# A change to a kernel

A Trainium2 kernel in raw Bass. Each change is traced through the code before it is run; then its result is given, and at the end why.

## The inputs

From the reference program:

~~~python
kernel_name = 'mk_lm_tower_d1_tok_ids768_r4_e3adf7'
~~~

The reference program's inputs, by name, type and shape:

~~~text
x: int32 [32, 128]
itok_BS_0_4999: int32 [32, 128]
mask_BS_i0_1: int32 [32, 128]
pos_BS: int32 [32, 128]
L0_tok_word_table: float32 [30522, 192]
L0_tok_domain_table: float32 [1250, 128]
L0_tok_pos_table: float32 [128, 192]
L0_tok_type_table: float32 [2, 192]
L0_tok_proj_w: float32 [192, 128]
L0_tok_proj_b: float32 [192]
L0_tok_ln_gamma: float32 [192]
L0_tok_ln_beta: float32 [192]
L0_attn_Wqr: float32 [192, 192]
L0_attn_Wqi: float32 [192, 192]
L0_attn_Wkr: float32 [192, 192]
L0_attn_Wki: float32 [192, 192]
L0_attn_Wv: float32 [192, 192]
L0_ffn_ln1_w: float32 [192]
L0_ffn_ln1_b: float32 [192]
L0_ffn_ln2_w: float32 [192]
L0_ffn_ln2_b: float32 [192]
L0_ffn_attn_qkv_w: float32 [192, 576]
L0_ffn_attn_qkv_b: float32 [576]
L0_ffn_attn_proj_w: float32 [192, 192]
L0_ffn_attn_proj_b: float32 [192]
L0_ffn_w_g: float32 [192, 8]
L0_ffn_exp_fc_w: float32 [8, 192, 768]
L0_ffn_exp_fc_b: float32 [8, 1, 768]
L0_ffn_exp_proj_w: float32 [8, 768, 192]
L0_ffn_exp_proj_b: float32 [8, 1, 192]
~~~

## The kernel

This version passes the check below. Parts that the changes do not touch are left out, as marked.

~~~python
from contextlib import ExitStack
import concourse.bass as bass
from concourse import mybir
F32 = mybir.dt.float32
F32R = mybir.dt.float32r
BF16 = mybir.dt.bfloat16
I32 = mybir.dt.int32
U32 = mybir.dt.uint32
ALU = mybir.AluOpType
ACT = mybir.ActivationFunctionType
AX = mybir.AxisListType
SEQS, SEQ, HID = 32, 128, 192
REST = HID - 128
TOKENS = SEQS * SEQ
HEADS, HEAD_DIM = 12, 16
GROUP = 4
GROUPS = SEQS // GROUP
BLOCKS = 3
JOBS = GROUP * BLOCKS
EXPERTS, TOPK, FF = 8, 2, 768
FF_CHUNKS = FF // 128
CAP = (TOPK * 5 * TOKENS) // (4 * EXPERTS)
CAP += CAP % 2
SLOTS = EXPERTS * CAP
# ... lines 25 to 29 left out
RING = 3
# ... lines 31 to 35 left out
def back_fills_causal(slot):
# ... lines 37 to 41 left out
    fills += [("logits", 0)] if slot == 19 else []
    fills += [("logitsT", 0)] if slot == 20 else []
    return fills
def projections(slot, count):
    return [("proj", k) for k in range(count) if max(0, k - 2) == slot]
# ... lines 47 to 56 left out
class Phase:
    def __init__(self, sem, name, front, back, prep, values_per_fill):
# ... lines 59 to 70 left out
        self.step = {}
        self.sem, self.name = sem, name
    def named(self, what):
        if what not in self.step:
            self.step[what] = self.sem(f"{self.name}_{what}")
        return self.step[what]
class Turn:
    def __init__(self, first, front=None, back=None, prep=None, loops=1):
        self.front, self.back, self.prep, self.first = front, back, prep, first
        self.by_slot = [[(role, f) for role, some in (("front", front), ("back", back), ("prep", prep)) if some
                         for f in {"front": some[0].front, "back": some[0].back,
                                   "prep": some[0].prep}[role](slot)]
# ... lines 83 to 86 left out
        self.end = first + self.fills * loops
    def place(self, k, g):
        n = self.first + k
        return n % RING, n // RING + ((g - 1) * (self.fills // RING) if self.loops > 1 else 0)
    def groups(self, g):
        return [some and (some[0], g + some[1]) for some in (self.front, self.back, self.prep)]
    def schedule(self, g):
        shift = {"front": 0, "back": 1, "prep": -1}
        roles = {"front": self.front, "back": self.back, "prep": self.prep}
        by_slot = [[(roles[role][0], g + roles[role][1] + shift[role], f) for role, f in fills]
                   for fills in self.by_slot]
        flat = [f for fills in self.by_slot for _, f in fills]
        places = {f: self.place(k, g) for k, f in enumerate(flat)}
        places["input"] = self.place(-1, g)
        return by_slot, places
def tower_kernel(nc, ids, kinds, word_table, domain_table, pos_table, kind_rows, domain_w, mag_qk, mag_v,
                 causal_qk, causal_qk_b, causal_v, ln_cols, rows, out_w, gate_w, fc_w, fc_b, pj_w, pj_b, out):
    ctx = ExitStack()
    with ctx:
# ... lines 106 to 109 left out
        def sem(name):
            return ctx.enter_context(nc.semaphore(name))
        token_in = nc.dram_tensor("token_in", [TOKENS, 256], F32, kind="Internal").ap()
        token_out = nc.dram_tensor("token_out", [TOPK * TOKENS, HID], F32, kind="Internal").ap()
# ... lines 114 to 116 left out
        resid = sb("resid", [128, SEQS, HID])
        xin = sb("xin", [128, SEQS, HID])
        logits = sb("logits", [128, SEQS, EXPERTS])
        ident = sb("ident", [128, 128])
        causal = sb("causal", [128, 128])
        zeros = sb("zeros", [128, HID])
# ... lines 123 to 130 left out
        xn = sb("xn", [128, GROUP, 256])
# ... lines 132 to 147 left out
        id_all = sb("id_all", [128, 3, SEQS], I32)
# ... lines 149 to 176 left out
        number = work[:, 3840:3968]
        below = sb("below", [128, 128], BF16)
        ones_b = sb("ones_b", [128, 128], BF16)
        one_f = sb("one_f", [128, TOPK * SEQS])
        token_no = work[:, 1472:1536]
        scratch = work[:, 0:1536].rearrange("p (a n) -> p a n", n=256)
        best = scratch[:, 0, :].rearrange("p (t e) -> p t e", e=8)
        best_at = scratch[:, 1, :].bitcast(U32).rearrange("p (t e) -> p t e", e=8)
        choice = sb("choice", [128, TOPK, SEQS])
        hot = scratch[:, 2, :].bitcast(BF16).rearrange("p (t e) -> p t e", e=EXPERTS)
        rank_e = work[:, 768:1280].rearrange("p (t e) -> p t e", e=EXPERTS)
        rank = sb("rank", [128, TOPK, SEQS])
        keep = sb("keep", [128, TOPK, SEQS])
        slot_f = work[:, 1280:1472].rearrange("p (a n) -> p a n", a=3)
        at_i = scratch[:, 0, :].bitcast(I32).rearrange("p (a n) -> p a n", a=4)
        at_f = scratch[:, 1, :].rearrange("p (a n) -> p a n", a=4)
        LOW, HIGH = 128, SLOTS // 128
        PAIRS_AT_ONCE, HOT_RING = 4, 3
        low_hot = q_hi[:, :, :, :].rearrange("p b s k -> p (b s k)").rearrange(
            "p (r c n) -> p r c n", r=HOT_RING, c=PAIRS_AT_ONCE)
# ... lines 197 to 202 stand in the diff
        weight = sb("weight", [128, TOPK, SEQS])
        gap = sb("gap", [128, 3, SEQS])
        fc_bias = sb("fc_bias", [128, EXPERTS, FF_CHUNKS])
        mag = Phase(sem, "mag", front_fills_magnitude, back_turns, prep_fills_embedding, 2)
        cau = Phase(sem, "cau", front_fills_causal, back_fills_causal, prep_fills, 1)
        ring_full = [sem(f"ring_full{i}") for i in range(RING)]
        ring_free = [sem(f"ring_free{i}") for i in range(RING)]
        last = GROUPS - 1
        lead = Turn(0, prep=(mag, 1))
        mag_first = Turn(lead.end, front=(mag, 0), prep=(mag, 1))
        mag_loop = Turn(mag_first.end, front=(mag, 0), back=(mag, -1), prep=(mag, 1), loops=GROUPS - 2)
        mag_last = Turn(mag_loop.end, front=(mag, 0), back=(mag, -1), prep=(cau, -last))
        bridge = Turn(mag_last.end, front=(cau, 0), back=(mag, last), prep=(cau, 1))
        cau_loop = Turn(bridge.end, front=(cau, 0), back=(cau, -1), prep=(cau, 1), loops=GROUPS - 2)
# ... lines 217 to 222 stand in the diff
        mag_w_loaded = sem("mag_w_loaded")
        mag_w_high = sem("mag_w_high")
        mag_w_split = sem("mag_w_split")
        cau_w_loaded = sem("cau_w_loaded")
        cau_w_high = sem("cau_w_high")
        cau_w_split = sem("cau_w_split")
        zero_filled = sem("zero_filled")
        id_copied = sem("id_copied")
        word_got = sem("word_got")
        dom_got = sem("dom_got")
        pos_got = sem("pos_got")
        gather_used = sem("gather_used")
        logits_ready = sem("logits_ready")
        z_ready = sem("z_ready")
        z_kept = sem("z_kept")
        z_used = sem("z_used")
        raw = probs[:, :, :, :].rearrange("p j h k -> p (j h k)")
        def raw_weights(m):
            place, n = (raw, 3 * 768) if m == 3 else (work, 2 * 768)
            return (place[:, 0:n].rearrange("p (c m n) -> p c m n", c=2, m=m),
                    place[:, n:n + 2 * HID].rearrange("p (c n) -> p c n", c=2))
        raw_fc = vals[:, :, :, :].rearrange("p s h d -> p (s h d)").rearrange("p (c n) -> p c n", c=2)
        fc_hi = k_hi[:, :, :, :, :].rearrange("p b s m k -> p (b s m k)").rearrange("p (u c n) -> p u c n", u=2, c=2)
        fc_lo = k_lo[:, :, :, :, :].rearrange("p b s m k -> p (b s m k)").rearrange("p (u c n) -> p u c n", u=2, c=2)
        pj_w_sb = work[:, 2 * FF:2 * FF + 2 * FF_CHUNKS * HID].rearrange("p (u c n) -> p u c n", u=2, c=FF_CHUNKS)
        pj_bias = got[:, 0:EXPERTS * HID].rearrange("p (e n) -> p e n", e=EXPERTS)
        slot_x = [square[:, i, :, :, :].rearrange("p h m k -> p h (m k)") for i in range(2)] + [xn[:, 0:2, :]]
        hidden = raw.rearrange("p (u f t) -> p u f t", u=2, f=FF_CHUNKS)
        OUT_RING = 5
        slot_y = z_t[:, :, :].rearrange("p c t -> p (c t)")[:, 0:OUT_RING * HID].rearrange(
            "p (t d) -> p t d", t=OUT_RING)
        TAKE_TILES, TAKE_RING = 4, 4
        taken = raw.rearrange("p (r k t d) -> p r k t d", r=TAKE_RING, k=TOPK, t=TAKE_TILES)
        ps_x = [ps_ring[:, 2, :], ps_ctx[:, :]]
        TURNS = [len(range(i, CAP_TILES // 2, 2)) for i in range(2)]
        def turn_place(e, m):
            return m % 2, e * TURNS[m % 2] + m // 2
        route = sem("route")
        hot_ready = sem("hot_ready")
# ... lines 262 to 267 stand in the diff
        map_ready = sem("map_ready")
        rows_stored = sem("rows_stored")
        number_made = sem("number_made")
        src_copied = sem("src_copied")
        dst_copied = sem("dst_copied")
        bias_loaded = sem("bias_loaded")
        raw_loaded = sem("raw_loaded")
        raw_split = sem("raw_split")
        fc_high = sem("fc_high")
        pj_loaded = [sem(f"pj_loaded{u}") for u in range(2)]
        pj_used = [sem(f"pj_used{u}") for u in range(2)]
        x_loaded = [sem(f"x_loaded{c}") for c in range(3)]
        x_turned = [sem(f"x_turned{c}") for c in range(3)]
        ex_turn_full = [sem(f"ex_turn_full{i}") for i in range(2)]
        ex_turn_free = [sem(f"ex_turn_free{i}") for i in range(2)]
        ex_whole = sem("ex_whole")
        ex_high = sem("ex_high")
        FC_RING = 3
        fc_full = [sem(f"fc_full{i}") for i in range(FC_RING)]
        gelu_done = [sem(f"gelu_done{i}") for i in range(FC_RING)]
        y_full = [sem(f"y_full{i}") for i in range(2)]
        y_free = [sem(f"y_free{i}") for i in range(2)]
        y_stored = [sem(f"y_stored{i}") for i in range(OUT_RING)]
        rows_taken = [sem(f"rows_taken{i}") for i in range(TAKE_RING)]
# ... lines 292 to 298 stand in the diff
            eng.sem_inc(wait_ended, 1)
        @blk.sync
        def _(sp):
# ... lines 302 to 308 stand in the diff
            load(ln_c[:, :], ln_cols)
            for i in range(4):
                load(row_c[:, i, :], rows[i:i + 1, :].to_broadcast([128, HID]))
            load(o_w[:, 0, :], out_w[0:128, :])
            load(o_w[0:REST, 1, :], out_w[128:HID, :])
            load(g_w[:, 0, :], gate_w[0:128, :])
            load(g_w[0:REST, 1, :], gate_w[128:HID, :])
            load(qk_b[:, :], causal_qk_b)
            for w_src, v_src, done, after in ((mag_qk, mag_v, mag_w_loaded, None),
                                              (causal_qk, causal_v, cau_w_loaded, mag)):
# ... lines 319 to 324 stand in the diff
                load(raw_qk[REST:128, 1, :, :], w_src[128:HID, :, :], done)
# ... lines 326 to 338 stand in the diff
                tiles = xin[:, bass.ds(GROUP * g, GROUP), :]
                sp.dma_start(rows_[:, :, 0:HID], tiles).then_inc(rows_stored, 16)
                sp.dma_start(rows_[:, :, HID:256], tiles[:, :, 128:HID]).then_inc(rows_stored, 16)
            sp.wait_ge(cau.pv_done, JOBS * GROUPS + 2)
            for e in range(EXPERTS):
                sp.dma_start(pj_bias[:, e, :], pj_b[e:e + 1, :].to_broadcast([128, HID])).then_inc(bias_loaded, 16)
            with sp.Fori(0, EXPERTS // 2, 1) as r:
                for u in range(2):
                    e = r * 2 + u
                    sp.wait_ge(raw_split, e + 1)
                    for dst, rows_ in ((raw_fc[:, 0, :], slice(0, 128)), (raw_fc[0:REST, 1, :], slice(128, HID)),
                                       (raw_fc[REST:128, 1, :], slice(128, HID))):
                        sp.dma_start(dst, fc_w[bass.ds(e, 1), rows_, :].rearrange("e p n -> p (e n)")
                                     ).then_inc(raw_loaded, 16)
                    sp.wait_ge(hot_ready, 1)
                    sp.wait_ge(pj_used[u], r + 1)
                    sp.dma_start(pj_w_sb[:, u, :, :], pj_w[bass.ds(e, 1), :, :].rearrange(
                        "e (c p) n -> p (e c) n", p=128)).then_inc(pj_loaded[u], 16)
            for i in range(OUT_RING):
                sp.wait_ge(y_stored[i], 16 * EXPERTS * CAP_TILES // OUT_RING)
            for q in range(SEQS // TAKE_TILES):
                o = q % TAKE_RING
                if q >= TAKE_RING:
                    sp.wait_ge(token_done, TAKE_TILES * (q - TAKE_RING + 1))
                for k in range(TOPK):
                    row = k * TOKENS + 128 * TAKE_TILES * q
                    sp.dma_start(taken[:, o, k, :, :], token_out[row:row + 128 * TAKE_TILES, :].rearrange(
                        "(t p) d -> p t d", p=128)).then_inc(rows_taken[o], 16)
        @blk.gpsimd
        def _(pool):
            gp = nc.gpsimd
            gp.memset(zeros[:, :], 0.0).then_inc(const_made, 1)
            gp.memset(half[:, :], -0.5)
            gp.memset(kind_hot[:, :], 1.0)
            gp.memset(ident[:, :], 0.0)
            gp.memset(causal[:, :], 0.0)
            gp.iota(kind_sc[:, 0:1], pattern=[[0, 1]], base=-1, channel_multiplier=2,
                    allow_small_or_imprecise_dtypes=True)
            gp.iota(kind_sc[:, 1:2], pattern=[[0, 1]], base=1, channel_multiplier=-1,
                    allow_small_or_imprecise_dtypes=True)
            gp.memset(below[:, :], 1.0)
            gp.memset(ones_b[:, :], 1.0)
            gp.memset(one_f[:, :], 1.0)
            gp.memset(vals[:, :, :, :], 0.0).then_inc(const_made, 1)
            pool.wait_ge(const_made, 2)
            gp.affine_select(out=ident[:, :], in_=ident[:, :], compare_op=ALU.not_equal, fill=1.0, base=0,
                             pattern=[[-1, 128]], channel_multiplier=1)
            gp.affine_select(out=below[:, :], in_=below[:, :], compare_op=ALU.is_gt, fill=0.0, base=0,
                             pattern=[[1, 128]], channel_multiplier=-1)
# ... lines 388 to 394 stand in the diff
                pool.wait_ge(k, n + 1)
                gp.tensor_tensor(dst, dst, half[:, 0:dst.shape[1]], ALU.pow).then_inc(p.named(name), 1)
            def gathers(g):
                pool.wait_ge(mag.named("emb_affine0"), g + 1)
                gp.tensor_copy(id_now[:, :, :], id_all[:, :, bass.ds(GROUP * g, GROUP)]).then_inc(id_copied, 1)
                pool.wait_ge(id_copied, g + 1)
                apart(pool)
                for table, dst, done, i in ((domain_table, got_dom, dom_got, 1), (word_table, got_word, word_got, 0),
                                            (pos_table, got_pos, pos_got, 2)):
                    for s in range(GROUP):
                        gp.indirect_dma_start(dst[:, s, :], None, table[:, :],
                                              bass.IndirectOffsetOnAxis(id_now[:, i, s:s + 1], 0)
                                              ).then_inc(done, 16)
            def embedding_norms(g):
                pool.wait_ge(mag.named("emb_moments"), g + 1)
                apart(pool)
                power(g, moments[:, :, 1], rstd[:, 0, :], WORD_EPS, mag, "emb_rstd", 0)
                pool.wait_ge(mag.named("x_moments"), g + 1)
                apart(pool)
                power(g, moments[:, :, 1], rstd[:, 1, :], LN_EPS, mag, "x_rstd", 0)
            def negate_max_roots(g):
                for s in range(GROUP):
                    pool.wait_ge(mag.named("max_root_done"), GROUP * g + s + 1)
                    apart(pool)
                    gp.tensor_scalar(neg_max[:, s, :], row_root[:, s, :], -1.0, None,
                                     ALU.mult).then_inc(mag.neg_max_done, 1)
# ... lines 421 to 425 left out
            def put_row(e, u, t):
                pool.wait_ge(y_free[t % 2], e * (CAP_TILES // 2) + t // 2 + 2)
                apart(pool)
                gp.indirect_dma_start(token_out[:, :], bass.IndirectOffsetOnAxis(slots_now[:, u, 1, t:t + 1], 0),
                                      slot_y[:, t % OUT_RING, :], None, bounds_check=TOPK * TOKENS - 1,
# ... lines 431 to 435 left out
            def move_rows():
# ... lines 437 to 442 left out
                pool.wait_ge(zero_filled, 16 * ZERO_FILLS)
# ... lines 444 to 460 left out
            def layer_norm_scales(g):
# ... lines 462 to 467 left out
                gp.tensor_tensor(rstd[:, 2, :], moments[:, :, 1], rstd[:, 0, :], ALU.mult).then_inc(k, 1)
                pool.wait_ge(k, 2 * n + 1)
                gp.tensor_tensor(rstd[:, 3, :], rstd[:, 2, :], rstd[:, 0, :], ALU.mult).then_inc(k, 1)
# ... lines 471 to 486 left out
            def one_pass(turn, number):
                front, back, prep = turn.groups(number)
                if back and back[0] is cau:
# ... lines 490 to 492 left out
                if prep and prep[0] is mag:
# ... lines 494 to 497 left out
                if front and front[0] is mag:
# ... lines 499 to 507 left out
            one_pass(cau_last, GROUPS - 1)
            one_pass(tail, GROUPS)
            gp.iota(number, pattern=[[1, 128]], base=0, channel_multiplier=0,
                    allow_small_or_imprecise_dtypes=True)
            gp.iota(token_no, pattern=[[0, TOPK], [128, SEQS]], base=1, channel_multiplier=1,
# ... lines 513 to 515 left out
        def _(pe):
            for i in range(RING):
                pe.sem_inc(ring_free[i], 1)
# ... lines 519 to 531 left out
            def taken_out(p, d, f, own):
                i, n = d[f]
                if i != own:
                    pe.wait_ge(ring_free[i], n + 2)
            def fill(p, g, f, place, d):
                i, n = place
                kind, s = f
                pe.wait_ge(ring_free[i], n + 1)
                dst = ps_ring[:, i, :]
                if kind == "xT":
                    pe.wait_ge(p.x_ready, GROUP * (g + 1) + 2 * s + 2)
                    for t in range(2):
                        for c in range(2):
                            last = transpose(dst[:, 256 * t + 128 * c:256 * t + 128 * c + 128],
                                             xn[:, 2 * s + t, 128 * c:128 * c + 128])
# ... lines 547 to 565 left out
                elif kind == "embed":
                    taken_out(p, d, ("domT", s), i)
                    pe.wait_ge(p.named("kinds_done"), g + 2)
# ... lines 569 to 586 left out
                elif kind == "logits":
# ... lines 588 to 591 left out
                elif kind == "logitsT":
                    taken_out(p, d, ("logits", s), i)
# ... lines 594 to 605 left out
            def scores(p, g, j, d):
                s, b = divmod(j, 3)
                if j == 0:
                    taken_out(p, d, ("proj", 8 if p is mag else 5), None)
                for pair in range(2):
                    pe.wait_ge(p.scores_free, 2 * (JOBS * g + j) + pair + 1)
                    two = (2 * pair, 2 * pair + 1)
                    if p is mag:
# ... lines 614 to 625 left out
            def values_product(p, gb, j, d):
                s, b = divmod(j, 3)
                i, n = d[("probT", j)]
                pe.wait_ge(ring_free[i], n + 2)
# ... lines 630 to 636 left out
            def one_pass(turn, number):
                front, back, prep = turn.groups(number)
                by_slot, places = turn.schedule(number)
# ... lines 640 to 647 left out
            pe.wait_ge(const_loaded, CONST)
# ... lines 649 to 658 left out
            one_pass(cau_last, GROUPS - 1)
            one_pass(tail, GROUPS)
# ... lines 661 to 664 left out
            chunks = TOPK * SEQS // PAIRS_AT_ONCE
            for q in range(chunks):
                pe.wait_ge(hots_made, q + 1)
                k, at = divmod(q, chunks // TOPK)
                for j in range(PAIRS_AT_ONCE):
                    last = pe.matmul(ps_scores[:, 2 + k, 0:HIGH], low_hot[:, q % HOT_RING, j, :],
                                     high_hot[:, q % HOT_RING, j, :], start=(at == 0 and j == 0),
                                     stop=(at == chunks // TOPK - 1 and j == PAIRS_AT_ONCE - 1))
# ... lines 673 to 745 left out
        def _(act):
            sc = nc.scalar
            def split_weights_high(loaded, done, m):
                act.wait_ge(loaded, 6 * 16)
                raw_qk, raw_v = raw_weights(m)
                sc.activation(w_hi[:, :, 0:m, :], raw_qk, ACT.Copy).then_inc(done, 1)
                sc.activation(v_hi[:, :, :], raw_v, ACT.Copy).then_inc(done, 1)
            def fill(p, f, place, d):
# ... lines 754 to 756 left out
                if kind in ("embed", "out", "logitsT", "probT", "ctx"):
# ... lines 758 to 760 left out
                if kind == "xT":
                    two = slice(256 * s, 256 * s + 256)
                    by_chunk = src.rearrange("p (s c t) -> p c s t", s=2, c=2)
                    if p is mag:
                        sc.activation(x_hi[:, :, two].rearrange("p c (s t) -> p c s t", s=2), by_chunk,
                                      ACT.Copy).then_inc(p.high_done, 1)
                    else:
                        if s > 0:
                            fi, fn = d[("xT", s - 1)]
                            act.wait_ge(ring_free[fi], fn + 2)
                        for c in range(2):
                            last = sc.activation(x_full[:, c, :].rearrange("p (s t) -> p s t", s=2),
                                                 by_chunk[:, c, :, :], ACT.Identity, bias=ln_c[:, 2 + c:3 + c],
                                                 scale=ln_c[:, c:c + 1])
                        last.then_inc(p.high_done, 1)
                elif kind == "proj":
# ... lines 777 to 779 left out
                    if p is mag:
                        sc.activation(dst, view, ACT.Copy).then_inc(p.high_done, 1)
                    else:
                        sc.activation((cau_q, cau_k)[m][:, b, :, :], view, ACT.Identity,
                                      bias=qk_b[:, s:s + 1]).then_inc(ring_free[i], 1)
                elif kind == "value":
                    if p is mag:
                        sc.activation(vals[:, 2 * s:2 * s + 2, :, 0:HEAD_DIM],
                                      src[:, 0:2 * HID].rearrange("p (s h d) -> p s h d", s=2, h=HEADS),
                                      ACT.Copy).then_inc(ring_free[i], 1)
                elif kind == "domT":
                    sc.activation(dom_t[:, 2 * s:2 * s + 2, :], src[:, 0:256].rearrange("p (s t) -> p s t", s=2),
                                  ACT.Copy).then_inc(ring_free[i], 1)
                elif kind == "ctxT":
                    sc.activation(ctxn_t, src[:, 0:256].rearrange("p (c t) -> p c t", c=2),
                                  ACT.Copy).then_inc(ring_free[i], 1)
                elif kind == "zT":
                    sc.activation(z_t[:, 0, tok], src[:, 0:128], ACT.Identity, bias=ln_c[:, 6:7],
                                  scale=ln_c[:, 4:5]).then_inc(z_used, 1)
                    sc.activation(z_t[0:REST, 1, tok], src[0:REST, 128:256], ACT.Identity,
                                  bias=ln_c[0:REST, 7:8], scale=ln_c[0:REST, 5:6]).then_inc(ring_free[i], 1)
                elif kind == "logits":
                    sc.activation(gate_t, src[0:EXPERTS, :],
                                  ACT.Copy).then_inc(ring_free[i], 1)
            def exps(p, gb, j):
                s, b = divmod(j, 3)
                if b == 0:
                    if p is cau:
# ... lines 808 to 811 left out
                for h in range(4):
                    last = sc.activation(probs[:, j, h, :], probs[:, j, h, :], ACT.Exp,
                                         bias=neg_max[:, s, 4 * b + h:4 * b + h + 1],
                                         scale=1.0 if p is mag else -1.0)
                last.then_inc(p.exp_done, 1)
            early = {"mag": 0, "cau": 6}
            def squares(g, j):
                act.wait_ge(mag.max_done, JOBS * g + j + 1)
                for pair in range(2):
                    act.wait_ge(mag.scores_full, 2 * (JOBS * g + j) + pair + 1)
                    h = slice(2 * pair, 2 * pair + 2)
                    sc.activation(square[:, j % 2, h, :, :].rearrange("p h m k -> p h (m k)"),
                                  ps_scores[:, h, 0:256], ACT.Square).then_inc(mag.scores_free, 1)
            def roots(g, s):
                act.wait_ge(mag.max_done, JOBS * g + 3 * s + 3 + 2)
                sc.activation(row_root[:, s, :], row_max[:, s, :], ACT.Sqrt, scale=1.0 / HEAD_DIM
                              ).then_inc(mag.named("max_root_done"), 1)
                sc.activation(probs[:, 3 * s:3 * s + 3, :, :], probs[:, 3 * s:3 * s + 3, :, :],
                              ACT.Sqrt, scale=1.0 / HEAD_DIM).then_inc(mag.named("root_done"), 1)
            def copy_ctx(p, gb, s):
                act.wait_ge(p.pv_done, JOBS * gb + 3 * s + 3 + 2)
                sc.activation(ctx_t[:, :, :], ps_ctx[:, 0:384].rearrange("p (b q) -> p b q", b=3),
                              ACT.Copy).then_inc(p.ctx_copied, 1)
            def one_pass(turn, number):
                front, back, prep = turn.groups(number)
                by_slot, places = turn.schedule(number)
                for slot in range(PASS_SLOTS):
# ... lines 839 to 850 left out
                    if front and front[0] is cau and 17 <= slot < 17 + early["cau"]:
                        exps(*front, slot - 17)
                    if front and front[0] is mag and slot >= JOBS:
                        j = slot - JOBS
                        squares(front[1], j)
                        if j >= 4 and (j - 4) % 3 == 0:
                            roots(front[1], (j - 4) // 3)
                    if turn is mag_last and slot == 18:
                        split_weights_high(cau_w_loaded, cau_w_high, 2)
                if front and front[0] is mag:
                    roots(front[1], 3)
            act.wait_ge(const_loaded, CONST)
            split_weights_high(mag_w_loaded, mag_w_high, 3)
            one_pass(lead, -1)
            one_pass(mag_first, 0)
            with act.Fori(1, GROUPS - 1, 1) as g:
                one_pass(mag_loop, g)
            one_pass(mag_last, GROUPS - 1)
            one_pass(bridge, 0)
            with act.Fori(1, GROUPS - 1, 1) as g:
                one_pass(cau_loop, g)
            one_pass(cau_last, GROUPS - 1)
# ... lines 873 to 878 stand in the diff
                sc.activation(fc_hi[:, u, :, :], raw_fc, ACT.Copy).then_inc(fc_high, 1)
            def whole_x(e, c):
                t0, nt = CHUNKS[c]
                for m in range(t0 // 2, (t0 + nt) // 2):
                    i, n = turn_place(e, m)
                    act.wait_ge(ex_turn_full[i], n + 1)
                    if m == 0:
                        act.wait_ge(ex_turn_free[0], e * TURNS[0] + 1)
                    else:
                        before, n = turn_place(e, m - 1)
                        act.wait_ge(ex_turn_free[before], n + 2)
                    by_part = ps_x[i].rearrange("p (t c k) -> p c t k", t=2, c=2)
                    for part in range(2):
                        last = sc.activation(x_full[:, part, :].rearrange("p (t k) -> p t k", t=2),
                                             by_part[:, part, :, :], ACT.Identity,
                                             bias=ln_c[:, 6 + part:7 + part], scale=ln_c[:, 4 + part:5 + part])
                    last.then_inc(ex_whole, 1)
            def gelus(e, c):
                nt = CHUNKS[c][1]
                for f_ in range(FF_CHUNKS):
# ... lines 899 to 901 left out
                    sc.activation(hidden[:, c % 2, f_, 0:128 * nt], ps_scores[:, i, 0:128 * nt], ACT.Gelu,
                                  bias=fc_bias[:, e, f_:f_ + 1]).then_inc(gelu_done[i], 1)
# ... lines 904 to 913 left out
            act.wait_ge(bias_loaded, 16 * (1 + EXPERTS))
# ... lines 915 to 921 left out
            for t in range(0, SEQS, 4):
                act.wait_ge(token_done, t + 4)
                act.dma_start(out[t:t + 4].rearrange("t p d -> p t d"), resid[:, t:t + 4, :]).then_inc(out_stored, 16)
            act.wait_ge(out_stored, 16 * (SEQS // 4))
        @blk.vector
        def _(dve):
            ve = nc.vector
            f = lambda a: a.bitcast(F32)
            def split_weights_low(loaded, high, done, m):
                dve.wait_ge(loaded, 6 * 16)
                dve.wait_ge(high, 2)
# ... lines 933 to 936 left out
            def negate_imaginary_keys():
                for w in (w_hi, w_lo):
                    v = w[:, :, 2, :].rearrange("p c (h x) -> p c h x", x=32)[:, :, :, 0:HEAD_DIM]
                    ve.tensor_scalar(v, f(v), -1.0, None, ALU.mult).then_inc(mag_w_split, 1)
            def fill(p, g, fl, place):
# ... lines 942 to 944 left out
                free = ring_free[i]
                two = slice(256 * s, 256 * s + 256)
                hl = slice(REST, 128)
                if kind == "xT":
                    dve.wait_ge(p.high_done, high_count(p, g + 1 if kind == "xT" else g, fl))
                    if p is mag:
# ... lines 951 to 962 left out
                elif kind == "proj" and p is mag:
# ... lines 964 to 971 left out
                elif kind == "value" and p is cau:
# ... lines 973 to 987 left out
                elif kind == "ctx":
# ... lines 989 to 993 left out
                    ve.tensor_tensor(ctx_n[:, 0:HID].rearrange("p (h d) -> p h d", h=HEADS), v[:, :, 0:HEAD_DIM],
                                     recip[:, :].unsqueeze(2).to_broadcast([128, HEADS, HEAD_DIM]),
                                     ALU.mult).then_inc(free, 1)
                    dve.wait_ge(free, n + 2)
                    if p is mag:
# ... lines 999 to 1015 left out
                elif kind == "logitsT":
                    dve.wait_ge(ring_full[i], n + 1)
                    ve.tensor_copy(logits[:, bass.ds(GROUP * (g - 1), GROUP), :],
                                   src[:, 0:GROUP * EXPERTS].rearrange("p (t e) -> p t e", t=GROUP)
                                   ).then_inc(free, 1)
            def high_count(p, g, fl):
                kind, s = fl
                per = 2 + (9 if p is mag else 0)
                return per * g + (s if kind == "xT" else 2 + s) + 1
            def normalise_z(p, gb, s):
# ... lines 1026 to 1030 left out
                ve.tensor_scalar(z[:, s % 2, :], xin[:, t, :], z_moments[:, 0:1], rstd[:, 4, 0:1],
                                 ALU.subtract, ALU.mult).then_inc(z_ready, 1)
            def maxima(p, g, j):
                s, b = divmod(j, 3)
                for pair in range(2):
                    if p is mag:
# ... lines 1037 to 1040 left out
                    for h in (2 * pair, 2 * pair + 1):
                        if p is mag:
# ... lines 1043 to 1045 left out
                        if p is mag:
                            last = ve.tensor_tensor_reduce(out=probs[:, j, h, :], in0=a, in1=c, scale=1.0,
                                                           scalar=-3.0e38, op0=ALU.add, op1=ALU.max,
                                                           accum_out=row_max[:, s, 4 * b + h:4 * b + h + 1])
                        else:
                            last = ve.tensor_tensor_reduce(out=probs[:, j, h, :], in0=a, in1=c,
                                                           scale=-(HEAD_DIM ** -0.5), scalar=3.0e38,
                                                           op0=ALU.add, op1=ALU.min,
                                                           accum_out=neg_max[:, s, 4 * b + h:4 * b + h + 1])
                    if p is cau:
                        last.then_inc(cau.scores_free, 1)
                if p is mag:
                    last.then_inc(p.max_done, 1)
            def lay_kinds(g):
                ve.tensor_scalar(kind_hot[0:2, :], kind_i[:, bass.ds(512 * g, 512)], kind_sc[:, 0:1],
                                 kind_sc[:, 1:2], ALU.mult, ALU.add).then_inc(mag.named("kinds_done"), 1)
# ... lines 1062 to 1076 left out
            def scale_tile(dst, src, s, r):
                return ve.tensor_scalar(dst, src, moments[:, s, 0:1], rstd[:, r, s:s + 1], ALU.subtract, ALU.mult)
            def dup_view(a):
                return a.unsqueeze(1).to_broadcast([128, 2, REST])
            def embedding_step(g, slot, places):
# ... lines 1082 to 1086 left out
                elif slot == 14:
                    i, n = places[("embed", 1)]
                    dve.wait_ge(ring_free[i], n + 2)
# ... lines 1090 to 1097 left out
                elif slot in (16, 17):
                    i_row, op, src = ((0, ALU.mult, got_word[:, :, :]), (1, ALU.add, tiles))[slot - 16]
                    dve.wait_ge(mag.named("emb_affine0" if i_row else "emb_scaled"), g + 1 + i_row)
                    ve.tensor_tensor(tiles, src, row_c[:, i_row, :].unsqueeze(1).to_broadcast([128, GROUP, HID]),
# ... lines 1102 to 1106 left out
                elif slot in (19, 20):
# ... lines 1108 to 1110 left out
                    for s in (2 * (slot - 19), 2 * (slot - 19) + 1):
                        t = GROUP * g + s
                        scale_tile(xn[:, s, 0:128], resid[:, t, 0:128], s, 1)
                        scale_tile(xn[:, s, 128:256].rearrange("p (c d) -> p c d", c=2),
                                   dup_view(resid[:, t, 128:HID]), s, 1).then_inc(mag.x_ready, 1)
            def causal_input_step(g, slot):
# ... lines 1117 to 1124 left out
                    dve.wait_ge(stats_done, 2 * g + 2)
                    apart(dve)
                    for s in range(GROUP):
                        last = ve.bn_aggr(moments[:, s, :], stats[:, s, :])
                    last.then_inc(cau.named("moments"), 1)
                elif slot in (17, 18):
                    if slot == 17:
                        dve.wait_ge(cau.named("moments"), g + 1)
                        dve.wait_ge(cau.named("first_rstd"), g + 1)
                    for s in (2 * (slot - 17), 2 * (slot - 17) + 1):
                        last = scale_tile(xin[:, GROUP * g + s, :], resid[:, GROUP * g + s, :], s, 0)
                    last.then_inc(in_done, 1)
                elif slot in (19, 20):
                    if slot == 19:
                        dve.wait_ge(in_done, 2 * g + 2)
                        dve.wait_ge(cau.named("second_rstd"), g + 1)
                    for s in (2 * (slot - 19), 2 * (slot - 19) + 1):
                        t = GROUP * g + s
                        r = rstd[:, 1, s:s + 1]
# ... lines 1144 to 1153 stand in the diff
                        normalise_z(*back, (slot - 7) // 3)
                    if front and slot >= JOBS:
                        maxima(*front, slot - JOBS)
                    if turn is mag_last and slot == 18:
                        split_weights_low(cau_w_loaded, cau_w_high, cau_w_split, 2)
                    if prep and prep[0] is mag:
# ... lines 1160 to 1179 stand in the diff
                pairs = TOPK * SEQS
                dve.wait_ge(number_made, 1)
                ve.tensor_tensor(hot[:, :, :], number[:, 0:EXPERTS].unsqueeze(1).to_broadcast([128, pairs, EXPERTS]),
                                 chosen.unsqueeze(2).to_broadcast([128, pairs, EXPERTS]),
                                 ALU.is_equal).then_inc(hot_ready, 1)
                dve.wait_ge(ranked, 1)
                dve.wait_ge(hot_ready, 1)
                total = ps_scores[:, 1, :].rearrange("p (t e) -> p t e", e=EXPERTS)
                for e in range(EXPERTS):
                    last = ve.tensor_tensor_scan(rank_e[:, :, e], one_f[:, :], total[:, :, e], 0.0,
                                                 ALU.mult, ALU.add)
                step(last)
                step(ve.tensor_tensor(rank_e[:, :, :], rank_e[:, :, :], total, ALU.subtract))
                step(ve.tensor_tensor(rank_e[:, :, :], rank_e[:, :, :],
                                      ps_scores[:, 0, :].rearrange("p (t e) -> p t e", e=EXPERTS), ALU.add))
                step(ve.tensor_tensor(rank_e[:, :, :], rank_e[:, :, :], hot[:, :, :], ALU.mult))
                ranks = rank[:, :, :].rearrange("p k t -> p (k t)")
                keeps = keep[:, :, :].rearrange("p k t -> p (k t)")
                step(ve.tensor_reduce(ranks, rank_e[:, :, :], AX.X, ALU.add))
                step(ve.tensor_scalar(keeps, ranks, float(CAP), None, ALU.is_lt))
                step(ve.tensor_scalar(slot_f[:, 0, :], keeps, -float(SLOTS), float(SLOTS), ALU.mult, ALU.add))
                step(ve.tensor_tensor(slot_f[:, 0, :], slot_f[:, 0, :], ranks, ALU.add))
                step(ve.scalar_tensor_tensor(out=slot_f[:, 0, :], in0=chosen, scalar=float(CAP),
                                             in1=slot_f[:, 0, :], op0=ALU.mult, op1=ALU.add))
                low_i, high_i, low, high = at_i[:, 0, :], at_i[:, 1, :], at_f[:, 0, :], at_f[:, 1, :]
                step(ve.tensor_copy(at_i[:, 2, :], slot_f[:, 0, :]))
                step(ve.tensor_scalar(low_i, at_i[:, 2, :], LOW - 1, None, ALU.bitwise_and))
                step(ve.tensor_scalar(high_i, at_i[:, 2, :], LOW.bit_length() - 1, None, ALU.logical_shift_right))
                step(ve.tensor_copy(low, low_i))
                step(ve.tensor_copy(high, high_i))
                for q in range(pairs // PAIRS_AT_ONCE):
                    if q >= HOT_RING:
                        dve.wait_ge(hots_used, q - HOT_RING + 1)
                    some = slice(PAIRS_AT_ONCE * q, PAIRS_AT_ONCE * (q + 1))
# ... lines 1214 to 1224 stand in the diff
                step(ve.tensor_tensor(token, second, ps_scores[:, 2, 0:HIGH], ALU.add))
                ve.tensor_scalar(slot_src[:, :], token, -1.0, 0.0, ALU.add, ALU.max).then_inc(map_ready, 1)
                step(ve.tensor_scalar(second, second, 0.0, float(TOKENS), ALU.is_gt, ALU.mult))
                step(ve.tensor_scalar(empty, token, 0.0, float(4 * TOKENS), ALU.is_equal, ALU.mult))
                step(ve.tensor_tensor(token, token, second, ALU.add))
                step(ve.tensor_tensor(token, token, empty, ALU.add))
                ve.tensor_scalar(slot_dst[:, :], token, -1.0, None, ALU.add).then_inc(map_ready, 1)
                dve.wait_ge(gap_exp, 1)
                step(ve.tensor_scalar(gap[:, 2, :], gap[:, 1, :], 1.0, None, ALU.add))
                step(ve.reciprocal(weight[:, 0, :], gap[:, 2, :]))
                step(ve.tensor_tensor(weight[:, 1, :], gap[:, 1, :], weight[:, 0, :], ALU.mult))
                step(ve.tensor_tensor(weight[:, :, :], weight[:, :, :], keep[:, :, :], ALU.mult))
            def experts():
                dve.wait_ge(bias_loaded, 16 * (1 + EXPERTS))
                def split_weights(e, u):
                    dve.wait_ge(raw_loaded, 48 * e + 48)
                    dve.wait_ge(fc_high, e + 1)
                    ve.tensor_tensor(fc_lo[:, u, :, :], raw_fc, f(fc_hi[:, u, :, :]), ALU.subtract
                                     ).then_inc(raw_split, 1)
# ... lines 1244 to 1283 left out
            def combine():
                for t in range(SEQS + 1):
                    if t < SEQS:
                        q, at = divmod(t, TAKE_TILES)
                        dve.wait_ge(rows_taken[q % TAKE_RING], 16 * TOPK * (q // TAKE_RING + 1))
                        ve.scalar_tensor_tensor(out=resid[:, t, :], in0=taken[:, q % TAKE_RING, 0, at, :],
                                                scalar=weight[:, 0, t:t + 1], in1=resid[:, t, :],
                                                op0=ALU.mult, op1=ALU.add).then_inc(first_added, 1)
                    if t > 0:
# ... lines 1293 to 1295 left out
                        ve.scalar_tensor_tensor(out=resid[:, b, :], in0=taken[:, q % TAKE_RING, 1, at, :],
                                                scalar=weight[:, 1, b:b + 1], in1=resid[:, b, :],
                                                op0=ALU.mult, op1=ALU.add).then_inc(token_done, 1)
# ... lines 1299 to 1304 left out
            dve.wait_ge(const_loaded, CONST)
# ... lines 1306 to 1314 left out
            dve.wait_ge(mag.ctx_done, SEQS)
            with dve.Fori(1, GROUPS - 1, 1) as g:
                one_pass(cau_loop, g)
            one_pass(cau_last, GROUPS - 1)
            one_pass(tail, GROUPS)
# ... lines 1320 to 1323 left out
def kernel(**inputs):
# ... lines 1325 to 1335 left out
    pad = lambda a: np.concatenate(
        [a.reshape(-1, HEADS, HEAD_DIM), np.zeros((a.size // HID, HEADS, HEAD_DIM), a.dtype)], axis=2).reshape(-1, 384)
# ... lines 1338 to 1341 left out
    arrays = {
        "ids": np.stack([g("x"), g("itok_BS_0_4999"), g("pos_BS")]).transpose(2, 0, 1),
# ... lines 1344 to 1359 left out
        "fc_b": g(ffn + "exp_fc_b").reshape(EXPERTS, FF_CHUNKS, 128).transpose(2, 0, 1),
# ... lines 1361 to 1367 left out
    out = nc.dram_tensor("out", [SEQS, SEQ, HID], F32, kind="ExternalOutput").ap()
# ... lines 1369 to 1371 left out
~~~

## The check

Each version is built for the chip and then run in the instruction-level simulator with its race detector on. The run must end, and the outputs must be finite and agree with the reference within bounds. A version can fail by a data race, a semaphore race, a deadlock, NaN or inf, wrong values, a read of memory that it has not written, or a refusal by the build. The simulator fills memory that was never written with NaN and refuses most reads of bytes that still belong to an earlier tile.

## Change 1, to the kernel above

~~~diff
--- before.py
+++ after.py
@@ -197,6 +197,8 @@
         high_hot = q_lo[:, :, :, :].rearrange("p b s k -> p (b s k)")[:, 0:HOT_RING * PAIRS_AT_ONCE * HIGH].rearrange(
             "p (r c n) -> p r c n", r=HOT_RING, c=PAIRS_AT_ONCE)
         slots_now = sb("slots_now", [128, 2, 2, CAP_TILES], I32)
+        high_one = xn[:, :, :].rearrange("p s d -> p (s d)")[:, 0:HOT_RING * PAIRS_AT_ONCE * HIGH].rearrange(
+            "p (r c n) -> p r c n", r=HOT_RING, c=PAIRS_AT_ONCE)
         of_slot = scratch[:, 2, 0:240].rearrange("p (a n) -> p a n", a=3)
         slot_src = sb("slot_src", [128, HIGH], I32)
         slot_dst = sb("slot_dst", [128, HIGH], I32)
@@ -217,6 +219,7 @@
         cau_last = Turn(cau_loop.end, front=(cau, 0), back=(cau, -1))
         tail = Turn(cau_last.end, back=(cau, -1))
         const_loaded = sem("const_loaded")
+        ids_loaded = sem("ids_loaded")
         const_made = sem("const_made")
         ident_ready = sem("ident_ready")
         wait_ended = sem("wait_ended")
@@ -262,6 +265,7 @@
         ranked = sem("ranked")
         gap_ready = sem("gap_ready")
         gap_exp = sem("gap_exp")
+        ones_made = sem("ones_made")
         hots_made = sem("hots_made")
         hots_used = sem("hots_used")
         mapped = sem("mapped")
@@ -292,7 +296,7 @@
         first_added = sem("first_added")
         token_done = sem("token_done")
         out_stored = sem("out_stored")
-        CONST = 14 * 16
+        CONST = 13 * 16
         ZERO_FILLS = TOPK * TOKENS // 1024
         blk = ctx.enter_context(nc.Block())
         def apart(eng):
@@ -302,7 +306,7 @@
             n = 0
             def load(dst, src, done=const_loaded):
                 sp.dma_start(dst, src).then_inc(done, 16)
-            load(id_all[:, :, :], ids)
+            load(id_all[:, :, :], ids, ids_loaded)
             load(kind_i, kinds)
             load(kind_w[:, :], kind_rows)
             load(dom_w[:, :], domain_w)
@@ -319,6 +323,12 @@
                 m = w_src.shape[1]
                 raw_qk, raw_v = raw_weights(m)
                 if after is not None:
+                    sp.wait_ge(const_made, 1)
+                    sp.wait_ge(mag.named("kinds_done"), 2)
+                    for t in range(ZERO_FILLS):
+                        sp.dma_start(token_out[1024 * t:1024 * (t + 1), :].rearrange("(k p) d -> p k d", p=128),
+                                     zeros[:, :].unsqueeze(1).to_broadcast([128, 8, HID])
+                                     ).then_inc(zero_filled, 16)
                     sp.wait_ge(mag.named("kinds_done"), GROUPS)
                 load(raw_qk[:, 0, :, :], w_src[0:128, :, :], done)
                 load(raw_qk[0:REST, 1, :, :], w_src[128:HID, :, :], done)
@@ -326,13 +336,6 @@
                 load(raw_v[:, 0, :], v_src[0:128, :], done)
                 load(raw_v[0:REST, 1, :], v_src[128:HID, :], done)
                 load(raw_v[REST:128, 1, :], v_src[128:HID, :], done)
-                if after is None:
-                    sp.wait_ge(const_made, 1)
-                    for t in range(ZERO_FILLS):
-                        sp.dma_start(token_out[1024 * t:1024 * (t + 1), :].rearrange("(k p) d -> p k d", p=128),
-                                     zeros[:, :].unsqueeze(1).to_broadcast([128, 8, HID])
-                                     ).then_inc(zero_filled, 16)
-            sp.dma_start(fc_bias[:, :, :], fc_b).then_inc(bias_loaded, 16)
             with sp.Fori(0, GROUPS, 1) as g:
                 sp.wait_ge(z_kept, GROUP * g + GROUP + 2)
                 rows_ = token_in[bass.ds(GROUP * 128 * g, GROUP * 128), :].rearrange("(t p) d -> p t d", p=128)
@@ -388,7 +391,7 @@
             gp.affine_select(out=causal[:, :], in_=causal[:, :], compare_op=ALU.is_ge, fill=MASKED, base=0,
                              pattern=[[-1, 128]], channel_multiplier=1)
             gp.memset(vals[:, :, :, HEAD_DIM:HEAD_DIM + 1], 1.0).then_inc(ident_ready, 1)
-            pool.wait_ge(const_loaded, CONST)
+            pool.wait_ge(ids_loaded, 16)
             def power(n, src, dst, eps, p, name, base):
                 k = p.named(name + "_eps")
                 gp.tensor_scalar(dst, src, eps, None, ALU.add).then_inc(k, 1)
@@ -873,6 +876,13 @@
             one_pass(tail, GROUPS)
             act.wait_ge(gap_ready, 1)
             sc.activation(gap[:, 1, :], gap[:, 0, :], ACT.Exp).then_inc(gap_exp, 1)
+            for q in range(TOPK * SEQS // PAIRS_AT_ONCE):
+                act.wait_ge(ones_made, q + 1)
+                for j in range(PAIRS_AT_ONCE):
+                    c = PAIRS_AT_ONCE * q + j
+                    last = sc.activation(high_hot[:, q % HOT_RING, j, :], high_one[:, q % HOT_RING, j, :], ACT.Copy,
+                                         scale=token_no[:, c:c + 1])
+                last.then_inc(hots_made, 1)
             def expert_weights_high(e, u):
                 act.wait_ge(raw_loaded, 48 * e + 48)
                 apart(act)
@@ -1144,10 +1154,26 @@
                         ve.tensor_scalar(xn[:, s, 0:128], xin[:, t, 0:128], r, None, ALU.mult)
                         ve.tensor_scalar(xn[:, s, 128:256].rearrange("p (c d) -> p c d", c=2),
                                          dup_view(xin[:, t, 128:HID]), r, None, ALU.mult).then_inc(cau.x_ready, 1)
+            count = [0]
+            def step(ins):
+                count[0] += 1
+                ins.then_inc(route, 1)
+                dve.wait_ge(route, count[0])
+            def order_experts(first, end):
+                for t in range(first, end):
+                    last = ve.max(best[:, t, :], logits[:, t, :])
+                step(last)
+                for t in range(first, end):
+                    last = ve.max_index(best_at[:, t, :], best[:, t, :], logits[:, t, :])
+                step(last)
             def one_pass(turn, number):
                 front, back, prep = turn.groups(number)
                 by_slot, places = turn.schedule(number)
                 for slot in range(PASS_SLOTS):
+                    if turn is tail and slot == 19:
+                        i, n = cau_last.schedule(number - 1)[1][("logitsT", 0)]
+                        dve.wait_ge(ring_free[i], n + 2)
+                        order_experts(0, SEQS - GROUP)
                     for p, g, fl in by_slot[slot]:
                         fill(p, g, fl, places[fl])
                     if back and back[0] is cau and slot >= 7 and (slot - 7) % 3 == 0 and (slot - 7) // 3 < GROUP:
@@ -1160,20 +1186,10 @@
                         embedding_step(prep[1], slot, places)
                     elif prep:
                         causal_input_step(prep[1], slot)
-            count = [0]
-            def step(ins):
-                count[0] += 1
-                ins.then_inc(route, 1)
-                dve.wait_ge(route, count[0])
             def route_tokens():
                 for i in range(RING):
                     dve.wait_ge(ring_free[i], (tail.end - i - 1) // RING + 1 + 1)
-                for t in range(SEQS):
-                    last = ve.max(best[:, t, :], logits[:, t, :])
-                step(last)
-                for t in range(SEQS):
-                    last = ve.max_index(best_at[:, t, :], best[:, t, :], logits[:, t, :])
-                step(last)
+                order_experts(SEQS - GROUP, SEQS)
                 ve.tensor_tensor(gap[:, 0, :], best[:, :, 1], best[:, :, 0], ALU.subtract).then_inc(gap_ready, 1)
                 step(ve.tensor_copy(choice[:, :, :], best_at[:, :, 0:TOPK].rearrange("p t k -> p k t")))
                 chosen = choice[:, :, :].rearrange("p k t -> p (k t)")
@@ -1214,11 +1230,10 @@
                     ve.tensor_tensor(low_hot[:, q % HOT_RING, :, :],
                                      number.unsqueeze(1).to_broadcast([128, PAIRS_AT_ONCE, LOW]),
                                      low[:, some].unsqueeze(2).to_broadcast([128, PAIRS_AT_ONCE, LOW]), ALU.is_equal)
-                    for j in range(PAIRS_AT_ONCE):
-                        c = PAIRS_AT_ONCE * q + j
-                        last = ve.tensor_scalar(high_hot[:, q % HOT_RING, j, :], number[:, 0:HIGH], high[:, c:c + 1],
-                                                token_no[:, c:c + 1], ALU.is_equal, ALU.mult)
-                    last.then_inc(hots_made, 1)
+                    ve.tensor_tensor(high_one[:, q % HOT_RING, :, :],
+                                     number[:, 0:HIGH].unsqueeze(1).to_broadcast([128, PAIRS_AT_ONCE, HIGH]),
+                                     high[:, some].unsqueeze(2).to_broadcast([128, PAIRS_AT_ONCE, HIGH]),
+                                     ALU.is_equal).then_inc(ones_made, 1)
                 dve.wait_ge(hots_used, pairs // PAIRS_AT_ONCE)
                 second, token, empty = (of_slot[:, i, :] for i in range(3))
                 step(ve.tensor_copy(second, ps_scores[:, 3, 0:HIGH]))
~~~

### Trace

1. The hunks in order.
 - Hunk 1 adds `high_one`, a view of `xn` with 3 x 4 x HIGH elements.
 - Hunk 2 adds semaphore `ids_loaded`; hunk 3 adds `ones_made`.
 - Hunk 4 changes `CONST` from 14 x 16 to 13 x 16.
 - Hunk 5 makes the load of `id_all` increment `ids_loaded`.
 - Hunk 6 puts the zero fills of `token_out` in the second weight trip, behind `const_made` 1 and `kinds_done` 2.
 - Hunk 7 deletes the old zero fills and the line `sp.dma_start(fc_bias[:, :, :], fc_b).then_inc(bias_loaded, 16)`.
 - Hunk 8 makes Pool wait on `ids_loaded` 16 in place of `const_loaded`.
 - Hunk 9 adds 64 ScalarE copies from `high_one` to `high_hot`, scaled by `token_no`, which increment `hots_made`.
 - Hunk 10 moves `count` and `step`, adds `order_experts`, and calls it at slot 19 of `tail`.
 - Hunk 11 leaves only the last GROUP sequences for `route_tokens`.
 - Hunk 12 has VectorE write `high_one` and increment `ones_made`.

2. Size of `high_one`. CAP = 2 x 5 x 4096 / 32 = 1280, SLOTS = 10240, HIGH = 80. The view takes 3 x 4 x 80 = 960 of the 4 x 256 = 1024 elements of `xn`. It fits, and no new SBUF is allocated.

3. Could `xn` still be in use when VectorE writes `high_one`? The printed users of `xn` are the xT transposes, which belong to prep groups, and `slot_x[2]`, which belongs to the experts. `cau_last` and `tail` have no prep, and `route_tokens` waits for every `ring_free` at its final count, so the transposes have finished. The expert rows need the slot map, and the map is built only after `dve.wait_ge(hots_used, pairs // PAIRS_AT_ONCE)`. Both ends are ordered.

4. The three-stage ring, with pairs = 64 and 16 chunks. At q = 0 VectorE writes `low_hot[0]` and `high_one[0]` and sets `ones_made` to 1. ScalarE passes `act.wait_ge(ones_made, q + 1)` with 1, makes four copies, and sets `hots_made` to 1. PE passes its wait for 1. At q = 3 VectorE first waits for `hots_used` 1. PE chunk 0 is then done, and it ran after ScalarE's chunk 0, so `low_hot[0]`, `high_one[0]` and `high_hot[0]` are all free. At q = 9 the wait is for 7, which covers chunk 6 in the same slot. At q = 15 the wait is for 13, which covers chunk 12. ScalarE needs no `hots_used` wait of its own, because `ones_made` q + 1 carries VectorE's.

5. Does PE still see `low_hot`? It is written ahead of the instruction that increments `ones_made`, on VectorE's in-order queue; that increment leads to `hots_made`. The Trainium skill's PSUM page says the VectorE and ScalarE queues are strict FIFO and that engine-attached updates fire on completion. The pair before the edit had the same form, with one increment on the last instruction. This chain closes.

6. Operands of the new copy. The skill's ScalarE page gives `func(scale * in + bias)` with scale as an immediate or a per-partition pointer, so `scale=token_no[:, c:c + 1]` is a legal [128, 1] operand in SBUF. `token_no` is written by Pool's iota before `number_made`; its increment stands in left-out lines. VectorE waits on `number_made` before any `ones_made`, so ScalarE inherits that order. The product, 0 or 1 times the token number, equals the old two-op result.

7. Const loads. Those left on `const_loaded` are `kind_i`, `kind_w`, `dom_w`, `ln_c`, four of `row_c`, two of `o_w`, two of `g_w`, and `qk_b`: 3 + 1 + 4 + 2 + 2 + 1 = 13. `CONST` = 208 is met exactly. Pool's visible input from these loads is `id_all`, covered by `ids_loaded` 16.

8. Zero fills. Four DMAs (8192 / 1024 = 8, correction below) wait for `kinds_done` 2. The embed fill waits `g + 2` where g is the prep group minus one, so `kinds_done` reaches prep group plus one; 2 means group 1 has been laid out. The mag weight loads are issued earlier in SP's loop, so this wait does not hold back what it depends on.

9. Correction to step 8: `ZERO_FILLS` = 2 x 4096 / 1024 = 8 DMAs. Pool waits `16 * ZERO_FILLS` = 128, and 8 increments of 16 give 128. The count closes.

10. The early ordering in `tail`. In `cau_last` number is 7, back is group 6, and the back shift makes g = 7, so `logitsT` writes `logits` rows 4 x 6 = 24 to 27. `order_experts(0, 28)` reads rows 0 to 27, after `dve.wait_ge(ring_free[i], n + 2)` for that very fill. The remaining rows 28 to 31 are ordered in `route_tokens`, after all rings drain. `step` counts continue across both calls, since `count` is shared: 2, then 4. `best` and `best_at` lie in `work[:, 0:512]`, and the printed cau raw weights there were consumed by VectorE itself at `mag_last` slot 18. Other views of `work` may stand in left-out lines; those cannot be checked.

11. What goes with the deleted `fc_bias` line? It supplied one increment of 16 to `bias_loaded`. The waits are `act.wait_ge(bias_loaded, 16 * (1 + EXPERTS))` and, in `experts()`, `dve.wait_ge(bias_loaded, 16 * (1 + EXPERTS))`. Both want 144. Is the load re-added? No added line of any hunk names `fc_bias` or `bias_loaded`.

12. The remaining increments: `for e in range(EXPERTS):` loads `pj_bias[:, e, :]`, each with 16, for 8 x 16 = 128. Before the edit the total was 16 + 128 = 144, exactly the wait, and the "1 +" in the wait stands for `fc_bias`. Could a left-out line have supplied another 16? Then the passing total would be 160, and a wait of 144 could pass with one load outstanding, which would not be a sound wait for all of them. The printed lines therefore give 128 and no more.

13. Consequence. SP goes on to the expert loop and waits on `raw_split` (its initial count is left out). VectorE's `raw_split` increment in `split_weights` comes after its own `bias_loaded` wait within `experts()`. ScalarE stops at the same count. No engine can raise 128 to 144, so SP also stalls, and the combine and output DMAs are never reached. The unwritten `fc_bias` would be a bad read in `gelus`, but that read lies behind the ScalarE wait, so it is never issued.

14. Ranking. The ring through `high_one`, the early ordering, and the moved fills close on the printed lines. The missing increment is certain on every schedule: 128 against a wait of 144 on ScalarE and VectorE. The forecast is a hang as the expert stage begins, ahead of any read of the bias.

Verdict before the run: it deadlocks (chance of passing: 3 in 100).

### Result

The version deadlocked.

~~~text
DeadlockException: Deadlock detected!
simulate(): machine quiescent with 5 timeline(s) still parked — deadlock:
  The program has branches, so an instruction said to be still to come may never run.
  Core 0: DVE is stuck at I-8829 (EventSemaphore, just before kernel.py:1257): bias_loaded (Sem163) is 128 and must be >= 144. Everything found on this core that adds to it has run; SP I-133 (DMACopy, kernel.py:347) is the last in program order.
  Core 0: ACT is stuck at I-6119 (EventSemaphore, just before kernel.py:889): bias_loaded (Sem163) is 128 and must be >= 144. Everything found on this core that adds to it has run; SP I-133 (DMACopy, kernel.py:347) is the last in program order.
  Core 0: PL is stuck at I-741 (EventSemaphore, just before kernel.py:432): y_free0 (Sem191) is 1 and must be >= 2. DVE I-8855 (TensorTensor, kernel.py:1278) would add 1, but comes 16 instructions after I-8829, where DVE is stuck; 29 more instructions would add to it.
  Core 0: PE is stuck at I-9444 (FusedRegOps, just before kernel.py:533): raw_split (Sem165) is 1 and must be >= 2. DVE I-8830 (TensorTensor, kernel.py:1257) would add 1, but comes 1 instruction after I-8829, where DVE is stuck; 5 more instructions would add to it.
  Core 0: SP is stuck at I-9394 (FusedRegOps, just before kernel.py:354): raw_split (Sem165) is 1 and must be >= 2. DVE I-8830 (TensorTensor, kernel.py:1257) would add 1, but comes 1 instruction after I-8829, where DVE is stuck; 5 more instructions would add to it.
~~~

## Why change 1 failed

Another version passed the same check. Against the failing version:

~~~diff
--- before.py
+++ after.py
@@ -336,6 +336,7 @@
                 load(raw_v[:, 0, :], v_src[0:128, :], done)
                 load(raw_v[0:REST, 1, :], v_src[128:HID, :], done)
                 load(raw_v[REST:128, 1, :], v_src[128:HID, :], done)
+            sp.dma_start(fc_bias[:, :, :], fc_b).then_inc(bias_loaded, 16)
             with sp.Fori(0, GROUPS, 1) as g:
                 sp.wait_ge(z_kept, GROUP * g + GROUP + 2)
                 rows_ = token_in[bass.ds(GROUP * 128 * g, GROUP * 128), :].rearrange("(t p) d -> p t d", p=128)
~~~

The message blames `bias_loaded`: it is 128 and both VectorE and ScalarE need 144.

Change 1 deletes `sp.dma_start(fc_bias[:, :, :], fc_b).then_inc(bias_loaded, 16)` along with the zero fills that it moves. It leaves `dve.wait_ge(bias_loaded, 16 * (1 + EXPERTS))` and the same wait on `act`. EXPERTS is 8, so both want 16 x 9 = 144. The eight `pj_bias` loads give 8 x 16 = 128, and the message says that everything found that adds to the semaphore has run.

The rest follows. VectorE's next `raw_split` increment stands one instruction behind its wait, so SP and PE wait for `raw_split` 2 at value 1. Pool waits for `y_free0` 2 at value 1, behind the same VectorE wait.

The one added line of the repair restores the load. This cures the fault: it gives the missing 16 and also fills `fc_bias`, which the Gelu activations take as bias.

The rule is plain arithmetic from the code: a wait above the sum of all increments never ends. A chip would hang as well (not run): the Trainium skill's page on debugging hangs lists unsatisfiable semaphore waits as a usual cause.

The trace in hindsight. The forecast was right. Step 12 decided it, with 128 against 144, and step 13 gave the stall of ScalarE and SP; it does not name PE and Pool, which the message also shows stuck.

Step 8 is false in "Four DMAs": `ZERO_FILLS` is 2 x 4096 / 1024 = 8, as step 9 corrects. Step 3 is false in "The printed users of `xn` are the xT transposes": VectorE's `scale_tile(xn[...` and causal-input writes are printed too. The transposes wait for them through `x_ready`, and VectorE waits for `ring_free` before it writes `high_one`.

Step 13's bad read of `fc_bias` lies behind the ScalarE wait; the passing version loads the buffer. Steps 6 and 10 rested partly on left-out lines. The message settles step 12's doubt about an unseen increment, since everything found that adds has run.

To carry over. When an edit moves or deletes a block of loads, list every semaphore that the removed lines increment and add up the remaining increments against each wait that still counts them.
